# A change to a kernel

A Trainium2 kernel in raw Bass. Each change is traced through the code before it is run; then its result is given, and at the end why.

## The inputs

From the reference program:

~~~python
kernel_name = 'mk_gnn_ffn_d2_gnn_r8_d1d545'
~~~

The reference program's inputs, by name, type and shape:

~~~text
x: float32 [1024, 512]
src: int32 [17408]
dst: int32 [17408]
L0_gnn_Wq: float32 [512, 512]
L0_gnn_bq: float32 [512]
L0_gnn_Wk: float32 [512, 512]
L0_gnn_bk: float32 [512]
L0_gnn_Wv: float32 [512, 512]
L0_gnn_bv: float32 [512]
L0_ffn_gate_w: float32 [512, 8]
L0_ffn_gate_b: float32 [8]
L0_ffn_w1: float32 [8, 512, 256]
L0_ffn_b1: float32 [8, 256]
L0_ffn_w2: float32 [8, 256, 512]
L0_ffn_b2: float32 [8, 512]
L1_gnn_W1: float32 [512, 1024]
L1_gnn_b1: float32 [1024]
L1_gnn_W2: float32 [1024, 512]
L1_gnn_b2: float32 [512]
L1_gnn_eps: float32 [1]
L1_ffn_Wq: float32 [512, 512]
L1_ffn_bq: float32 [512]
L1_ffn_Wk: float32 [512, 512]
L1_ffn_bk: float32 [512]
L1_ffn_Wv: float32 [512, 512]
L1_ffn_bv: float32 [512]
L1_ffn_Wo: float32 [512, 512]
L1_ffn_bo: float32 [512]
L1_ffn_g1: float32 [512]
L1_ffn_beta1: float32 [512]
L1_ffn_g2: float32 [512]
L1_ffn_beta2: float32 [512]
L1_ffn_Wg: float32 [512, 8]
L1_ffn_bg: float32 [8]
L1_ffn_W1: float32 [8, 512, 256]
L1_ffn_b1: float32 [8, 256]
L1_ffn_W2: float32 [8, 256, 512]
L1_ffn_b2: float32 [8, 512]
~~~

## The kernel

This version passes the check below. Parts that the changes do not touch are left out, as marked.

~~~python
import concourse.bass as bass
from concourse import mybir
F32 = mybir.dt.float32
F32R = mybir.dt.float32r
F16 = mybir.dt.float16
I32 = mybir.dt.int32
U32 = mybir.dt.uint32
ALU = mybir.AluOpType
ACT = mybir.ActivationFunctionType
X_AXIS = mybir.AxisListType.X
Copy, Identity = ACT.Copy, ACT.Identity
P = 128
def ds(i, n=1):
    return bass.ds(i, n)
def build(nc, a, out, ctx):
    N, D = a["x"].shape
    NE = a["src"].shape[0]
    NT, KT = N // P, D // P
    HALF = N // 2
    EC = NE // P
    NEXP, _, HID = a["L0_ffn_w1"].shape
    HB = HID // P
    GB = a["L1_gnn_W1"].shape[1] // P
    NH, DH = 8, D // 8
    NEG = 1000000.0
    TABLES = 2
    FIRST = 4
    QUADS = EC // 4
    assert EC % 4 == 0 and HB == 2 and GB == 8 and NT == 8 and KT == 4
    place = [((nc.sbuf_base + 31) // 32) * 32]
    def const(name, shape, dt):
        size = 2 if dt == F16 else 4
        for s in shape[1:]:
            size *= s
        t = nc.alloc_sbuf_tensor_at(name, shape, dt, offset=place[0])
        place[0] += (size + 31) // 32 * 32
        return t
# ... lines 38 to 54 left out
    BVA = const("BVA", [P, 2, KT], F32)
# ... lines 56 to 68 left out
    denom = const("denom", [P, 4], F32)
    rden = const("rden", [P, 4], F32)
    RAW = const("RAW", [P, 4, D], F32)
    WH = const("WH", [P, 8, D], F32R)
    wl_offset = place[0]
    WL = const("WL", [P, 8, D], F32R)
    X = const("X", [P, NT, D], F32)
    A0 = place[0]
    K = 1024
    def f(t):
        return t.bitcast(F32)
    def arena(name, shape, dt, kb):
        return nc.alloc_sbuf_tensor_at(name, shape, dt, offset=A0 + int(kb * K))
    XTH = arena("XTH", [P, KT, N], F32R, 0)
    XTL = arena("XTL", [P, KT, N], F32R, 16)
    SR = arena("SR", [P, NT, N], F32, 0)
    QH = arena("QH", [P, KT, N], F32R, 32)
    QL = arena("QL", [P, KT, N], F32R, 48)
    KH = arena("KH", [P, KT, N], F32R, 64)
    KL = arena("KL", [P, KT, N], F32R, 80)
    VH = arena("VH", [P, NT, D], F32R, 96)
    VL = arena("VL", [P, NT, D], F32R, 112)
    XN0 = arena("XN0", [P, NT, D], F32, 96)
    zeros = arena("zeros", [P, 2048], F32, 112)
    CT = arena("CT", [P, 4, N], F32, 32)
    PEN = arena("PEN", [P, 2, N], F32, 48)
    SM = arena("SM", [P, 2, N], F32, 56)
    CT1 = arena("CT1", [P, 2, N], F32, 88)
    PR = arena("PR", [P, 2, N], F32, 64)
    PTH = arena("PTH", [P, 2, N], F32R, 72)
    PTL = arena("PTL", [P, 2, N], F32R, 80)
    src_i = arena("src_i", [P, EC], I32, 120)
    dst_i = arena("dst_i", [P, EC], I32, 121)
    junk = arena("junk", [P, 2, 4, P], F32, 122)
    src16 = arena("src16", [P, EC], F16, 128)
    dst16 = arena("dst16", [P, EC], F16, 128.5)
    key = arena("key", [P, EC], F32, 129)
    key_spare = arena("key_spare", [P, EC], F32, 130)
    multi = arena("multi", [P, EC], F32, 131)
    index = arena("index", [P, EC], U32, 132)
    count = arena("count", [P, EC], F32, 133)
    moved = arena("moved", [P, EC], F32, 134)
    XN = arena("XN", [P, NT, D], F32, 32)
    HF = arena("HF", [P, HB, N], F32, 48)
    HH = arena("HH", [P, 2, HB, N], F32R, 56)
    HL = arena("HL", [P, 2, HB, N], F32R, 72)
    cmp4 = arena("cmp4", [P, 2, NT, NEXP, NEXP], F32, 88)
    XNH = arena("XNH", [P, NT, D], F32R, 48)
    XNL = arena("XNL", [P, NT, D], F32R, 64)
    CG = arena("CG", [P, 2, N], F32, 80)
    CGH = arena("CGH", [P, 2, N], F32R, 88)
    CGL = arena("CGL", [P, 2, N], F32R, 96)
    MF = arena("MF", [P, 2, N], F32, 80)
    MH = arena("MH", [P, 4, N], F32R, 48)
    ML = arena("ML", [P, 4, N], F32R, 64)
    AQH = arena("AQH", [P, 2, N], F32R, 48)
    AQL = arena("AQL", [P, 2, N], F32R, 56)
    AK = arena("AK", [P, 2, 2, N], F32R, 64)
    AV = arena("AV", [P, 2, 2, NT, P], F32R, 88)
    APH = arena("APH", [P, NT, HALF], F32R, 104)
    APL = arena("APL", [P, NT, HALF], F32R, 120)
    AP_ = arena("AP_", [P, 4, N], F32, -16)
    CXH = WH[:, 4:6, :].rearrange("p a b -> p (a b)")
    CXL = WH[:, 6:8, :].rearrange("p a b -> p (a b)")
    VF = nc.alloc_sbuf_tensor_at("VF", [P, 2, HALF], F32, offset=wl_offset + 4 * D * 4)
    WO = [(WH[:, 3, :], WL[:, 3, :]), (WL[:, 6, :], WL[:, 7, :])]
    rows1 = arena("rows1", [P, 4, D], F32, 112)
    assert A0 + 136 * K <= nc.sbuf_usable_end, (A0, nc.sbuf_usable_end)
    PS = nc.alloc_psum_tensor("PS", [P, 8, 512], F32)
    def banks(b, n=2):
        return PS[:, b:b + n, :].rearrange("p a b -> p (a b)")
    tables = [nc.dram_tensor(f"edge_table{r}", (N * N + P, 1), F32, kind="Internal").ap() for r in range(TABLES)]
    counts_d = nc.dram_tensor("counts", (N, N), F32, kind="Internal").ap()
    x_d = nc.dram_tensor("x_saved", (P, NT * D), F32, kind="Internal").ap()
    def sem(name):
        return nc.alloc_semaphore(name)
    x_in, edges_in, cols0_in, cols_in = sem("x_in"), sem("edges_in"), sem("cols0_in"), sem("cols_in")
    row0_in, row0b_in, rows1_in = sem("row0_in"), sem("row0b_in"), sem("rows1_in")
    zeros_set, tables_clear = sem("zeros_set"), [sem(f"table{r}_clear") for r in range(TABLES)]
    setup = sem("setup")
    keys_cast, keys_dve = sem("keys_cast"), sem("keys_dve")
    keyrow_ps, keyrow_used = sem("keyrow_ps"), [sem(f"keyrow_used{i}") for i in range(2)]
    dedup_dve, edges_ready = sem("dedup_dve"), sem("edges_ready")
    scattered = [sem(f"scattered{r}") for r in range(TABLES)]
    raw_in = [sem(f"raw_in{s}") for s in range(4)]
    w_hi, w_ready = sem("w_hi"), sem("w_ready")
    gw_hi, gw_ready = sem("gw_hi"), sem("gw_ready")
    def stage_semaphores(stage, names, **rings):
        one = {n: sem(f"{stage}_{n}") for n in names.split()}
        more = {n: [sem(f"{stage}_{n}{i}") for i in range(k)] for n, k in rings.items()}
        return {**one, **more}
    LN = stage_semaphores("norm", "dve var root xn")
    TR = stage_semaphores("xt", "ps hi done")
    Q0 = stage_semaphores("qkv0", "ps hi v_ps v_hi v_done s_ps s_done bias", lo=2)
    A = stage_semaphores("att0", "summed penalty m1 m2 exp rden stored", c_in=2, t_ps=2, t_hi=2, t_lo=2, av_ps=2, done=2)
    M = stage_semaphores("moe", "lg_ps gate_dve shifted g_exp gates gt_ps gt g_ps acc h_ps hh hl y_ps", w2used=2, gelu=2, yfree=4)
    G = stage_semaphores("gnn", "hi lo eps diag chi clo ps rt_hi rt_lo h_ps mh y_ps featsum", c_in=2, relu=2, ml=2, yfree=4)
    B = stage_semaphores("att1", "bq scaled q_ps q_hi q_lo k_ps k_hi k_lo v_ps v_f vt_ps v_hi v_lo s_ps mx exp rden norm "
                         "cx_hi cx_lo y_ps yfree bias x_saved x_back", q_twice=2, t_ps=2, t_hi=2, t_lo=2, pv_ps=2)
    row0c_in = sem("row0c_in")
    F = stage_semaphores("fin", "g1 n1 g2 beta done out")
    wq = {0: a["L0_gnn_Wq"], 1: a["L1_ffn_Wq"]}
    wk = {0: a["L0_gnn_Wk"], 1: a["L1_ffn_Wk"]}
    def colblock(w, n):
        return w.rearrange("(k p) n -> p k n", p=P)[:, :, ds(n * P, P)]
    U_FFN0 = 12
    U_GNN = U_FFN0 + 4 * NEXP
    U_ATT = U_GNN + 2 * GB
    U_MOE1 = U_ATT + 16
    def raw3(s):
        return RAW[:, s, :].rearrange("p (k n) -> p k n", k=KT)
    def wblk(t, s, k):
        return t[:, s, k * P:(k + 1) * P]
    def three_pass(pe, outs, lh, ll, rh, rl, first, last):
        for lhs, rhs, j in ((lh, rh, 0), (lh, rl, 1), (ll, rh, 2)):
            for o, r in zip(outs, rhs):
                got = pe.matmul(o, lhs, r, start=first and j == 0, stop=last and j == 2)
        return got
    def halves(t, k):
        return [t[:, k, h * HALF:(h + 1) * HALF] for h in range(2)]
    block = ctx.enter_context(nc.Block())
    @block.sync
    def _(sp):
        def wait(s, value):
            sp.wait_ge(s, value)
            if not isinstance(value, int):
                sp.nop(nofuse=True)
        def load(u, dst_ap, src_ap, s, j):
            if j is None or j >= 4:
                wait(w_ready, u - 3)
            sp.dma_start(dst_ap, src_ap).then_inc(raw_in[s], 16)
# ... lines 200 to 203 left out
        for r in range(TABLES):
            sp.dma_start(tables[r][0:N * N, :].rearrange("(p c f) o -> p c (f o)", p=P, c=4),
                         zeros[:, :].unsqueeze(1).to_broadcast([P, 4, 2048])).then_inc(tables_clear[r], 16)
            sp.dma_start(tables[r][N * N:N * N + P, :], zeros[:, 0:1]).then_inc(tables_clear[r], 16)
        sp.dma_start(X[:, :, :], a["x"].rearrange("(t p) d -> p t d", p=P)).then_inc(x_in, 16)
        with nc.allow_non_contiguous_dma(reason="biases, one feature per partition"):
# ... lines 210 to 227 left out
        for m, n in enumerate(("L0_ffn_b2", "L1_ffn_b2")):
            sp.dma_start(b2[:, m, :], a[n]).then_inc(cols_in, 16)
        sp.dma_start(eps1[:, 0:1], a["L1_gnn_eps"].partition_broadcast(P)).then_inc(cols_in, 16)
        def moe_load(u0, w1, w2):
            def load_w1(e, u, s):
                for b in range(HB):
                    load(u + b, raw3((s + b) % 4),
                         w1[ds(e)].rearrange("a (k p) h -> p (a k) h", p=P)[:, :, b * P:(b + 1) * P], (s + b) % 4, None)
            def load_w2(e, u, s):
                for b in range(HB):
                    load(u + b, RAW[:, (s + b) % 4, :],
                         w2[ds(e)].rearrange("a (k p) h -> p (a k) h", p=P)[:, b, :], (s + b) % 4, None)
            if u0 != U_FFN0:
                load_w1(0, u0, 0)
            with sp.Fori(0, NEXP - 1) as m:
                load_w1(m + 1, u0 + 2 + 4 * m, 2)
                load_w2(m, u0 + 4 + 4 * m, 0)
            load_w2(NEXP - 1, u0 + 4 * NEXP - 2, 2)
        for b in range(HB):
            load(U_FFN0 + b, raw3(b), a["L0_ffn_w1"][0].rearrange("(k p) h -> p k h", p=P)[:, :, b * P:(b + 1) * P], b, None)
        for r in range(TABLES):
            wait(scattered[r], 8 * (EC - FIRST) + 16 * FIRST * (1 - r))
        def count_in(t):
            if t >= 2:
                wait(A["summed"], t - 1)
                if t >= 4:
                    wait(A["m2"], t - 3)
                    wait(A["stored"], 16 * (t - 3))
            sp.dma_start(CT[:, t % 4, :], tables[0][t * P * N:(t + 1) * P * N, :].rearrange("(p f) o -> p (f o)", p=P)).then_inc(A["c_in"][t % 2], 16)
            sp.dma_start(CT1[:, t % 2, :], tables[1][t * P * N:(t + 1) * P * N, :].rearrange("(p f) o -> p (f o)", p=P)).then_inc(A["c_in"][t % 2], 16)
        def count_out(t):
            wait(A["summed"], t + 1)
            sp.dma_start(counts_d[t * P:(t + 1) * P, :], CT[:, t % 4, :]).then_inc(A["stored"], 16)
        wait(Q0["s_done"], NT)
        for t in range(NT):
            if t >= 2:
                count_out(t - 2)
            count_in(t)
        for t in range(NT - 2, NT):
            count_out(t)
        moe_load(U_FFN0, a["L0_ffn_w1"], a["L0_ffn_w2"])
        wait(Q0["bias"], 1)
        sp.dma_start(row0[:, :], a["L1_gnn_b2"].partition_broadcast(P)).then_inc(row0b_in, 16)
        wait(A["stored"], 16 * NT)
        for par in range(2):
            wait(M["w2used"][par], NEXP // 2)
        def gcount_in(t, par):
            sp.dma_start(CG[:, par, :], counts_d[ds(t * P, P), :]).then_inc(G["c_in"][par], 16)
        gcount_in(0, 0)
        gcount_in(1, 1)
        with sp.Fori(0, NT // 2 - 1) as i:
            for par in range(2):
                wait(G["clo"], 2 * i + par + 1)
                gcount_in(2 * i + par + 2, par)
        with sp.Fori(0, 2) as g:
            for n in range(4):
                load(U_GNN + 8 * g + n, raw3(n), colblock(a["L1_gnn_W1"], 4 * g + n), n, None)
            for n in range(4):
                load(U_GNN + 8 * g + 4 + n, RAW[:, n, :], a["L1_gnn_W2"][ds((4 * g + n) * P, P), :], n, None)
        wait(G["featsum"], 1)
        sp.dma_start(row0[:, :], a["L1_ffn_bo"].partition_broadcast(P)).then_inc(row0c_in, 16)
        def att_load(hp, j):
            n = ("L1_ffn_Wk", "L1_ffn_Wq", "L1_ffn_Wv", "L1_ffn_Wo")[j]
            if j < 3:
                load(U_ATT + 4 * hp + j, raw3(j), colblock(a[n], hp), j, None)
            else:
                load(U_ATT + 4 * hp + j, RAW[:, j, :], a[n][hp * P:(hp + 1) * P, :], j, None)
        def queries_twice(hp, half):
            wait(B["q_lo"], 4 * hp + 2 * half + 2)
            q = slice(half * HALF, (half + 1) * HALF)
            for t in (AQH, AQL):
                sp.dma_start(f(t[DH:P, 0, q]), f(t[0:DH, 0, q])).then_inc(B["q_twice"][half], 16)
                sp.dma_start(f(t[0:DH, 1, q]), f(t[DH:P, 1, q])).then_inc(B["q_twice"][half], 16)
# ... lines 301 to 309 left out
        for hp in range(KT - 1):
# ... lines 311 to 315 left out
            queries_twice(hp + 1, 1)
        wait(B["t_ps"][1], 2 * NT * KT)
        sp.dma_start(X[:, :, :].rearrange("p t d -> p (t d)"), x_d[:, :]).then_inc(B["x_back"], 16)
        wait(B["y_ps"], NT * KT)
# ... lines 320 to 322 left out
        for t in range(NT):
            wait(F["done"], t + 1)
            sp.dma_start(out[t * P:(t + 1) * P, :], X[:, t, :]).then_inc(F["out"], 16)
        wait(F["out"], 16 * NT)
    @block.gpsimd
    def _(gp):
        def wait(s, value):
            gp.wait_ge(s, value)
            if not isinstance(value, int):
                gp.nop(nofuse=True)
        gp.memset(zeros[:, :], 0.0).then_inc(zeros_set, 1)
        gp.memset(ident[:, :], 0.0).then_inc(setup, 1)
        gp.memset(ident16[:, :], 0.0).then_inc(setup, 1)
        gp.memset(ident1024[:, :], 0.0).then_inc(setup, 1)
        gp.memset(earlier[:, :], 257.0).then_inc(setup, 1)
        gp.memset(lower[:, :, :], 1.0).then_inc(setup, 1)
        gp.memset(neg_col[:, :], NEG).then_inc(setup, 1)
        wait(setup, 6)
        for t, v in ((ident, 1.0), (ident16, 1.0), (ident1024, 1024.0)):
            gp.affine_select(out=t[:, :], in_=t[:, :], compare_op=ALU.not_equal, fill=v,
                             base=0, pattern=[[-1, P]], channel_multiplier=1).then_inc(setup, 1)
        gp.affine_select(out=earlier[:, :], in_=earlier[:, :], compare_op=ALU.is_gt, fill=1.0,
                         base=0, pattern=[[-1, P]], channel_multiplier=1).then_inc(setup, 1)
        gp.affine_select(out=lower[:, :, :], in_=lower[:, :, :], compare_op=ALU.is_gt, fill=0.0,
                         base=0, pattern=[[1, NEXP], [-1, NEXP]], channel_multiplier=0).then_inc(setup, 1)
        gp.iota(spare[:, :], pattern=[[0, 1]], base=N * N, channel_multiplier=1,
                allow_small_or_imprecise_dtypes=True).then_inc(setup, 1)
        into = [0] * FIRST + [c % TABLES for c in range(FIRST, EC)]
        chunk_starts = set(range(0, 10, 2)) | set(range(10, QUADS, 3))
        for q in range(QUADS):
            if q in chunk_starts:
                wait(edges_ready, q + 1)
            for c in range(4 * q, 4 * q + 4):
                r, turn = into[c], into[:c].count(into[c])
                if turn:
                    wait(scattered[r], 16 * turn)
                else:
                    wait(tables_clear[r], 32)
                gp.indirect_dma_start(
                    out=tables[r], out_offset=bass.IndirectOffsetOnAxis(ap=index[:, c:c + 1], axis=0),
                    in_=count[:, c:c + 1], in_offset=None, compute_op=ALU.add).then_inc(scattered[r], 16)
        def split(u, turn, raw, slot, scaled=None, wh=None, wl=None):
            wait(raw_in[raw], 16 * (turn + 1))
            if scaled is not None:
                gp.tensor_scalar(RAW[:, raw, :], RAW[:, raw, :], DH ** -0.5, None, ALU.mult).then_inc(B["scaled"], 1)
                wait(B["scaled"], scaled + 1)
            wh = WH[:, slot, :] if wh is None else wh
            wl = WL[:, slot, :] if wl is None else wl
            gp.tensor_copy(wh, RAW[:, raw, :]).then_inc(w_hi, 1)
            wait(w_hi, u + 1)
            gp.tensor_tensor(wl, RAW[:, raw, :], f(wh), ALU.subtract).then_inc(w_ready, 1)
        wait(w_ready, U_FFN0)
        wait(Q0["ps"], 8)
        for b in range(HB):
            split(U_FFN0 + b, U_FFN0 // 4, b, b)
        def moe_split(which, u0, skip_first):
            if not skip_first:
                for b in range(HB):
                    split(u0 + b, u0 // 4, b, b)
            def pair(half, par, last=False):
                m = 2 * half + par
                if not last:
                    wait(M["h_ps"], which * (HB * NEXP) + 2 * m)
                    for b in range(HB):
                        split(u0 + 2 + 4 * m + b, u0 // 4 + m, 2 + b, 2 * (1 - par) + b)
                wait(M["w2used"][par], which * (NEXP // 2) + half)
                for b in range(HB):
                    if last:
                        split(u0 + 4 * NEXP - 2 + b, u0 // 4 + NEXP - 1, 2 + b, 4 + 2 * par + b)
                    else:
                        split(u0 + 4 + 4 * m + b, u0 // 4 + 1 + m, b, 4 + 2 * par + b)
            with gp.Fori(0, NEXP // 2 - 1) as i:
                pair(i, 0)
                pair(i, 1)
            pair(NEXP // 2 - 1, 0)
            pair(NEXP // 2 - 1, 1, last=True)
        wait(Q0["v_ps"], NT)
        moe_split(0, U_FFN0, True)
        wait(M["h_ps"], 2 * NEXP)
        for par in range(2):
            wait(M["w2used"][par], NEXP // 2)
        with gp.Fori(0, 2) as g:
            wait(G["h_ps"], 4 * g)
            for n in range(4):
# ... lines 407 to 425 left out
        def normalise(i):
            wait(B["rden"], i + 1)
            gp.tensor_scalar(AP_[:, i % 4, :], AP_[:, i % 4, :], rden[:, i % 4:i % 4 + 1], None,
                             ALU.mult).then_inc(B["norm"], 1)
        for j in range(4):
# ... lines 431 to 447 left out
        wait(B["x_back"], 16)
        gp.tensor_tensor(X[:, :, :], X[:, :, :], rows1[:, 3, :].unsqueeze(1).to_broadcast([P, NT, D]),
                         ALU.add).then_inc(F["beta"], 1)
    @block.scalar
    def _(act):
        def wait(s, value):
            act.wait_ge(s, value)
            if not isinstance(value, int):
                act.nop(nofuse=True)
        def copy(dst, src, s, **kw):
            act.activation(dst, src, Copy, **kw).then_inc(s, 1)
        def root(turn):
            act.wait_ge(LN["var"], turn + 1)
            act.activation(rstd[:, :], ve[:, :], ACT.Sqrt).then_inc(LN["root"], 1)
        def transposed(turn):
            for t in range(NT):
                act.wait_ge(TR["ps"], NT * turn + t + 1)
                copy(XTH[:, :, t * P:(t + 1) * P], PS[:, t % 2, :].rearrange("p (k n) -> p k n", k=KT), TR["hi"])
        def w_hi_of(u, turn, raw, slot):
            act.wait_ge(raw_in[raw], 16 * (turn + 1))
            copy(WH[:, slot, :], RAW[:, raw, :], w_hi)
        root(0)
        for u in range(4):
            w_hi_of(u, 0, u, u)
        transposed(0)
        act.wait_ge(cols0_in, 32)
        with act.Fori(0, 2) as i:
            for j in range(4):
                n = 2 * i + j // 2
                dst, bias = ((QH, bq0), (KH, bk0))[j % 2]
                wait(Q0["ps"], 4 * i + j + 1)
                act.activation(dst[:, ds(n), :].rearrange("p a n -> p (a n)"), banks(2 * (j % 2)), Identity,
                               bias=bias[:, ds(n)]).then_inc(Q0["hi"], 1)
                act.wait_ge(raw_in[j], 16 * i + 32)
                copy(WH[:, ds(4 * i + j), :].rearrange("p a n -> p (a n)"), RAW[:, j, :], w_hi)
        for t in range(NT):
            act.wait_ge(Q0["v_ps"], t + 1)
            copy(VH[:, t, :], PS[:, t % 4, :], Q0["v_hi"])
        for t in range(NT):
            act.wait_ge(Q0["s_ps"], t + 1)
            copy(SR[:, t, :], banks(4 + 2 * (t % 2)), Q0["s_done"], scale=-D ** -0.5)
        def no_edge(half, par):
            t = 2 * half + par
            act.wait_ge(A["summed"], t + 1)
            if t >= 2:
                act.wait_ge(A["m2"], t - 1)
            act.activation(PEN[:, par, :], CT[:, t % 4, :], ACT.Relu, bias=neg_col[:, 0:1], scale=-NEG).then_inc(A["penalty"], 1)
        def softmax(half, par):
            t = 2 * half + par
            act.wait_ge(A["m2"], t + 1)
            act.wait_ge(A["t_ps"][par], half)
            act.activation(PR[:, par, :], SM[:, par, :], ACT.Exp, bias=neg_max[:, par:par + 1], scale=-1.0,
                           accum_out=denom[:, par:par + 1]).then_inc(A["exp"], 1)
        def p_hi(half, par):
            act.wait_ge(A["t_ps"][par], half + 1)
            act.wait_ge(A["av_ps"][par], half)
            copy(PTH[:, par, :], banks(4 + 2 * par), A["t_hi"][par])
        no_edge(0, 0)
        no_edge(0, 1)
        softmax(0, 0)
        softmax(0, 1)
        p_hi(0, 0)
        for i in range(NT // 2 - 1):
            no_edge(i + 1, 0)
            softmax(i + 1, 0)
            p_hi(i, 1)
            no_edge(i + 1, 1)
# ... lines 515 to 529 left out
            def hidden(half, par):
                e = 2 * half + par
                for b in range(HB):
                    act.wait_ge(M["h_ps"], which * (HB * NEXP) + 2 * e + b + 1)
                    wait(M["hl"], which * (HB * NEXP) + 2 * e)
                    act.activation(HF[:, b, :], banks(2 * b), ACT.Gelu,
                                   bias=b1[:, ds(2 * e + b)]).then_inc(M["gelu"][b], 1)
                    act.wait_ge(M["gelu"][b], which * NEXP + e + 1)
                    act.wait_ge(M["w2used"][par], which * (NEXP // 2) + half)
                    copy(HH[:, par, b, :], HF[:, b, :], M["hh"])
            def transposed_gates():
                act.wait_ge(M["gt_ps"], 2 * which + 2)
                copy(gatesT[0:NEXP, :], PS[0:NEXP, 4:6, :].rearrange("p a b -> p (a b)"), M["gt"])
# ... lines 543 to 573 left out
        def q_hi(hp, half, bank=7):
            act.wait_ge(B["q_ps"], 2 * hp + half + 1)
            for h in range(2):
                r = slice(h * DH, (h + 1) * DH)
                act.activation(AQH[r, h, half * HALF:(half + 1) * HALF], PS[r, bank, :], Identity,
                               bias=bq1s[r, hp:hp + 1]).then_inc(B["q_hi"], 1)
        def k_hi(hp, half, bank=7):
            act.wait_ge(B["k_ps"], 2 * hp + half + 1)
            for h in range(2):
                r = slice(h * DH, (h + 1) * DH)
                act.activation(AK[r, hp % 2, h, half * HALF:(half + 1) * HALF], PS[r, bank, :], Identity,
                               bias=bk1[r, hp:hp + 1]).then_inc(B["k_hi"], 1)
        def v_copy(hp, half, bank=7):
            act.wait_ge(B["v_ps"], 2 * hp + half + 1)
            copy(VF[:, half, :], PS[:, bank, :], B["v_f"])
        def v_hi(hp, half, bank=7):
            act.wait_ge(B["vt_ps"], 2 * hp + half + 1)
            copy(AV[:, hp % 2, :, 4 * half:4 * half + 4, 0:DH],
                 PS[:, bank, :].rearrange("p (t h c) -> p h t c", t=4, h=2), B["v_hi"])
        def head_exp(i):
            act.wait_ge(B["mx"], i + 1)
            if i >= 4:
                act.wait_ge(B["t_ps"][1], i - 3)
            act.activation(AP_[:, i % 4, :], banks(2 * (i % 2)), ACT.Exp, bias=neg_max[:, i % 4:i % 4 + 1],
                           accum_out=denom[:, i % 4:i % 4 + 1]).then_inc(B["exp"], 1)
        def head_hi(i):
            for half in range(2):
                if i >= 4:
                    act.wait_ge(B["pv_ps"][half], i // 4)
                act.wait_ge(B["t_ps"][half], i + 1)
                copy(APH[:, 4 * half:4 * half + 4, (i % 4) * P:(i % 4 + 1) * P],
                     PS[:, 4 + half, :].rearrange("p (k q) -> p k q", k=4), B["t_hi"][half])
        def context_hi(g):
            hp, c, h = g // 4, (g // 2) % 2, g % 2
            act.wait_ge(B["pv_ps"][1], g + 1)
            if hp:
                act.wait_ge(B["y_ps"], NT * (hp - 1) + 4 * c + 4)
            r = slice(h * DH, (h + 1) * DH)
            act.activation(CXH[r, c * HALF:(c + 1) * HALF], PS[0:DH, 6, :], Identity,
                           bias=BVA[0:DH, h, hp:hp + 1]).then_inc(B["cx_hi"], 1)
        for half in range(2):
            k_hi(0, half, 4 + half)
            q_hi(0, half, 6 + half)
        for half in range(2):
            v_copy(0, half, half)
        for half in range(2):
# ... lines 620 to 645 left out
    def _(v):
        def lo(dst, src, hi, s):
            v.tensor_tensor(dst, src, f(hi), ALU.subtract).then_inc(s, 1)
        def lo_biased(dst, src, bias, hi, s):
            v.scalar_tensor_tensor(out=dst, in0=src, scalar=bias, in1=f(hi), op0=ALU.add, op1=ALU.subtract).then_inc(s, 1)
        def norm_stats(turn, t, x):
            seen = turn * (2 * NT + 4) + 2 * t
            v.bn_stats(stats[:, t, :], x).then_inc(LN["dve"], 1)
            v.wait_ge(LN["dve"], seen + 1)
            v.bn_aggr(mv[:, t, :], stats[:, t, :]).then_inc(LN["dve"], 1)
        def norm_root(turn):
            done = turn * (2 * NT + 4) + 2 * NT
            v.wait_ge(LN["dve"], done)
            v.tensor_scalar(ve[:, :], mv[:, :, 1], 1e-5, None, ALU.add).then_inc(LN["var"], 1)
            v.wait_ge(LN["root"], turn + 1)
            v.reciprocal(inv[:, :], rstd[:, :]).then_inc(LN["dve"], 1)
            v.wait_ge(LN["dve"], done + 1)
            v.scalar_tensor_tensor(out=sq[:, :], in0=inv[:, :], scalar=-0.5, in1=inv[:, :],
                                   op0=ALU.mult, op1=ALU.mult).then_inc(LN["dve"], 1)
            v.wait_ge(LN["dve"], done + 2)
            v.tensor_tensor(ve[:, :], sq[:, :], ve[:, :], ALU.mult).then_inc(LN["dve"], 1)
            v.wait_ge(LN["dve"], done + 3)
            v.scalar_tensor_tensor(out=rstd[:, :], in0=ve[:, :], scalar=1.5, in1=inv[:, :],
                                   op0=ALU.add, op1=ALU.mult).then_inc(LN["dve"], 1)
            v.wait_ge(LN["dve"], done + 4)
        def normalise_rows(turn, src, dst):
            norm_root(turn)
            for t in range(NT):
                v.tensor_scalar(dst[:, t, :], src[:, t, :], mv[:, t, 0:1], rstd[:, t:t + 1],
                                ALU.subtract, ALU.mult).then_inc(LN["xn"], 1)
        def transposed(turn):
            for t in range(NT):
                v.wait_ge(TR["hi"], NT * turn + t + 1)
                lo(XTL[:, :, t * P:(t + 1) * P], PS[:, t % 2, :].rearrange("p (k n) -> p k n", k=KT),
                   XTH[:, :, t * P:(t + 1) * P], TR["done"])
        v.wait_ge(edges_in, 32)
        v.tensor_copy(src16[:, :], src_i[:, :]).then_inc(keys_cast, 1)
# ... lines 683 to 690 left out
        def quad(q, par, turn):
            v.wait_ge(keyrow_used[par], turn)
            v.wait_ge(keyrow_ps, q + 1)
            for c in range(4):
                got = v.scalar_tensor_tensor(out=junk[:, par, c, :], in0=PS[:, 6 + par, c * P:(c + 1) * P],
                                             scalar=key[:, ds(4 * q + c)], in1=earlier[:, :],
                                             op0=ALU.is_equal, op1=ALU.mult, accum_out=multi[:, ds(4 * q + c)])
            got.then_inc(keyrow_used[par], 1)
        def leaders(q, n, chunk, waits):
            for par, w in waits:
                v.wait_ge(keyrow_used[par], w)
            c = ds(4 * q, 4 * n)
            v.scalar_tensor_tensor(out=count[:, c], in0=multi[:, c], scalar=256.0, in1=multi[:, c],
                                   op0=ALU.is_lt, op1=ALU.mult).then_inc(dedup_dve, 1)
            v.scalar_tensor_tensor(out=moved[:, c], in0=multi[:, c], scalar=256.0, in1=key_spare[:, c],
                                   op0=ALU.is_lt, op1=ALU.mult).then_inc(dedup_dve, 1)
            v.wait_ge(dedup_dve, 2 * chunk + 2)
            v.tensor_scalar(index[:, c], moved[:, c], spare[:, 0:1], None, ALU.add).then_inc(edges_ready, n)
# ... lines 709 to 721 left out
            for j in range(4):
                n = 2 * i + j // 2
                first = 10 + 12 * i + 3 * j
                for c in range(3):
                    quad(first + c, (3 * j + c) % 2, 5 + 6 * i + (3 * j + c) // 2)
                leaders(first, 3, 5 + 4 * i + j, [(p, 6 * i + 5 + (3 * j + 3 + 1 - p) // 2) for p in range(2)])
                dst, hi_, bias = ((QL, QH, bq0), (KL, KH, bk0))[j % 2]
                v.wait_ge(Q0["hi"], 4 * i + j + 1)
                lo_biased(dst[:, ds(n), :].rearrange("p a n -> p (a n)"), banks(2 * (j % 2)), bias[:, ds(n)],
                          hi_[:, ds(n), :].rearrange("p a n -> p (a n)"), Q0["lo"][j % 2])
                v.wait_ge(w_hi, 4 * i + j + 5)
                lo(WL[:, ds(4 * i + j), :].rearrange("p a n -> p (a n)"), RAW[:, j, :],
                   WH[:, ds(4 * i + j), :].rearrange("p a n -> p (a n)"), w_ready)
        for r in range(TABLES):
            v.wait_ge(tables_clear[r], 32)
        for t in range(NT):
            v.wait_ge(Q0["v_hi"], t + 1)
            lo(VL[:, t, :], PS[:, t % 4, :], VH[:, t, :], Q0["v_done"])
        v.wait_ge(row0_in, 16)
        v.tensor_tensor(X[:, :, :], X[:, :, :], row0[:, :].unsqueeze(1).to_broadcast([P, NT, D]), ALU.add).then_inc(Q0["bias"], 1)
        v.wait_ge(Q0["bias"], 1)
        def mask(half, par):
            t = 2 * half + par
            v.wait_ge(A["c_in"][par], 32 * half + 32)
            v.tensor_tensor(CT[:, t % 4, :], CT[:, t % 4, :], CT1[:, par, :], ALU.add).then_inc(A["summed"], 1)
            v.wait_ge(A["summed"], t + 1)
            v.wait_ge(Q0["s_done"], NT)
            if t >= 2:
                v.wait_ge(A["exp"], t - 1)
            v.scalar_tensor_tensor(out=SM[:, par, :], in0=CT[:, t % 4, :], scalar=1.0, in1=SR[:, t, :],
                                   op0=ALU.min, op1=ALU.mult).then_inc(A["m1"], 1)
            v.wait_ge(A["m1"], t + 1)
            v.wait_ge(A["penalty"], t + 1)
            v.tensor_tensor_reduce(SM[:, par, :], PEN[:, par, :], SM[:, par, :], 1.0, 3.0e38, ALU.add, ALU.min,
                                   neg_max[:, par:par + 1]).then_inc(A["m2"], 1)
        def p_lo(half, par):
            v.wait_ge(A["done"][par], half)
            v.wait_ge(A["exp"], 2 * half + par + 1)
            v.reciprocal(rden[:, par:par + 1], denom[:, par:par + 1]).then_inc(A["rden"], 1)
            v.wait_ge(A["t_hi"][par], half + 1)
            lo(PTL[:, par, :], banks(4 + 2 * par), PTH[:, par, :], A["t_lo"][par])
        def residual(half, par):
            t = 2 * half + par
            v.wait_ge(A["av_ps"][par], half + 1)
            v.wait_ge(A["rden"], t + 1)
            x = X[:, ds(t), :].rearrange("p a n -> p (a n)")
            v.scalar_tensor_tensor(out=x, in0=PS[:, par, :], scalar=rden[:, par:par + 1], in1=x,
                                   op0=ALU.mult, op1=ALU.add).then_inc(A["done"][par], 1)
            v.wait_ge(A["done"][par], half + 1)
            norm_stats(1, t, x)
        mask(0, 0)
# ... lines 773 to 783 left out
        residual(NT // 2 - 1, 1)
        v.wait_ge(A["done"][0], NT // 2)
        v.wait_ge(A["done"][1], NT // 2)
        def moe(turn, which, acc):
            transposed(turn)
# ... lines 789 to 793 left out
            def own(ins):
                ins.then_inc(M["gate_dve"], 1)
                steps[0] += 1
# ... lines 797 to 802 left out
            def wide(t):
                return t.unsqueeze(2).to_broadcast([P, NT, NEXP])
# ... lines 805 to 832 left out
            def hidden(half, par):
                e = 2 * half + par
                for b in range(HB):
                    v.wait_ge(M["hh"], which * (HB * NEXP) + 2 * e + b + 1)
                    lo(HL[:, par, b, :], HF[:, b, :], HH[:, par, b, :], M["hl"])
            def outputs(half, par, last=False):
                m = 2 * half + par
                for t in range(NT):
                    if t < NT - 1:
                        v.wait_ge(M["y_ps"], which * ((NT - 1) * NEXP) + (NT - 1) * m + t + 1)
                    else:
                        v.wait_ge(M["w2used"][par], which * (NEXP // 2) + half + 1)
                    v.scalar_tensor_tensor(out=acc[:, t, :], in0=PS[:, 4 + t % 4, :], scalar=gates[:, t, ds(m)],
                                           in1=acc[:, t, :], op0=ALU.mult, op1=ALU.add).then_inc(M["yfree"][t % 4], 1)
                    if last:
                        v.wait_ge(M["yfree"][t % 4], which * (2 * NEXP) + 2 * m + t // 4 + 1)
                        norm_stats((2, 5)[which], t, acc[:, t, :])
# ... lines 850 to 863 left out
            for b in range(4):
                v.wait_ge(M["yfree"][b], which * (2 * NEXP) + 2 * NEXP)
        v.wait_ge(A["stored"], 16 * NT)
        normalise_rows(1, X, XN)
        moe(1, 0, X)
# ... lines 869 to 872 left out
        def diagonal(t):
            v.wait_ge(G["c_in"][t % 2], 16 * (t // 2) + 16)
            c = CG[:, t % 2, t * P:(t + 1) * P]
            v.scalar_tensor_tensor(out=c, in0=ident[:, :], scalar=eps1[:, 1:2], in1=c,
                                   op0=ALU.mult, op1=ALU.add).then_inc(G["diag"], 1)
# ... lines 878 to 913 left out
        def q_lo(hp, half, bank=7):
            q = slice(half * HALF, (half + 1) * HALF)
            for h in range(2):
                r = slice(h * DH, (h + 1) * DH)
                v.wait_ge(B["q_hi"], 4 * hp + 2 * half + h + 1)
                lo_biased(AQL[r, h, q], PS[r, bank, :], bq1s[r, hp:hp + 1], AQH[r, h, q], B["q_lo"])
        def k_lo(hp, half, bank=7):
            q = slice(half * HALF, (half + 1) * HALF)
            for h in range(2):
                r, other = slice(h * DH, (h + 1) * DH), slice((1 - h) * DH, (2 - h) * DH)
                v.wait_ge(B["k_hi"], 4 * hp + 2 * half + h + 1)
                lo_biased(AK[other, hp % 2, h, q], PS[r, bank, :], bk1[r, hp:hp + 1], AK[r, hp % 2, h, q], B["k_lo"])
        def v_lo(hp, half, bank=7):
            v.wait_ge(B["v_hi"], 2 * hp + half + 1)
            t = slice(4 * half, 4 * half + 4)
            lo(AV[:, hp % 2, :, t, DH:P], PS[:, bank, :].rearrange("p (t h c) -> p h t c", t=4, h=2),
               AV[:, hp % 2, :, t, 0:DH], B["v_lo"])
        def maximum(i):
            v.wait_ge(B["s_ps"], i + 1)
            v.tensor_reduce(out=neg_max[:, i % 4:i % 4 + 1], in_=banks(2 * (i % 2)), axis=X_AXIS, op=ALU.max,
                            negate=True).then_inc(B["mx"], 1)
        def denominator(i):
            v.wait_ge(B["exp"], i + 1)
            v.reciprocal(rden[:, i % 4:i % 4 + 1], denom[:, i % 4:i % 4 + 1]).then_inc(B["rden"], 1)
        def head_lo(i):
            for half in range(2):
                v.wait_ge(B["t_hi"][half], i + 1)
                block_ = (slice(None), slice(4 * half, 4 * half + 4), slice((i % 4) * P, (i % 4 + 1) * P))
                lo(APL[block_], PS[:, 4 + half, :].rearrange("p (k q) -> p k q", k=4), APH[block_], B["t_lo"][half])
        def context_lo(g):
            hp, c, h = g // 4, (g // 2) % 2, g % 2
            v.wait_ge(B["cx_hi"], g + 1)
            q, r = slice(c * HALF, (c + 1) * HALF), slice(h * DH, (h + 1) * DH)
            lo_biased(CXL[r, q], PS[0:DH, 6, :], BVA[0:DH, h, hp:hp + 1], CXH[r, q], B["cx_lo"])
            v.wait_ge(B["cx_lo"], 2 * g + 1)
            v.tensor_tensor(CXL[r, q], PS[DH:P, 6, :], f(CXL[r, q]), ALU.add).then_inc(B["cx_lo"], 1)
        def output(hp, t, bank=7):
            v.wait_ge(B["y_ps"], NT * hp + t + 1)
            v.tensor_tensor(XN[:, t, :], XN[:, t, :], PS[:, bank, :], ALU.add).then_inc(B["yfree"], 1)
        for half in range(2):
            k_lo(0, half, 4 + half)
            q_lo(0, half, 6 + half)
        for half in range(2):
# ... lines 957 to 990 left out
        def scaled_rows(turn, g, g_done, add, b_done, dst):
            norm_root(turn)
            for t in range(NT):
                v.scalar_tensor_tensor(out=XN[:, t, :], in0=XN[:, t, :], scalar=mv[:, t, 0:1], in1=rows1[:, g, :],
                                       op0=ALU.subtract, op1=ALU.mult).then_inc(g_done, 1)
                if t:
                    v.wait_ge(g_done, t)
                    v.scalar_tensor_tensor(out=dst[:, t - 1, :], in0=XN[:, t - 1, :], scalar=rstd[:, t - 1:t], in1=add(t - 1),
                                           op0=ALU.mult, op1=ALU.add).then_inc(b_done, 1)
            v.wait_ge(g_done, NT)
            v.scalar_tensor_tensor(out=dst[:, NT - 1, :], in0=XN[:, NT - 1, :], scalar=rstd[:, NT - 1:NT], in1=add(NT - 1),
                                   op0=ALU.mult, op1=ALU.add).then_inc(b_done, 1)
# ... lines 1003 to 1005 left out
        v.wait_ge(F["beta"], 1)
        scaled_rows(5, 2, F["g2"], lambda t: X[:, t, :], F["done"], X)
    @block.tensor
    def _(pe):
        def transposes(turn, src, ready, before):
            for t in range(NT):
                pe.wait_ge(ready, before + t + 1)
                if t >= 2:
                    pe.wait_ge(TR["done"], NT * turn + t - 1)
                for k in range(KT):
                    got = pe.transpose(PS[:, t % 2, k * P:(k + 1) * P], src[:, t, k * P:(k + 1) * P], ident[:, :])
                got.then_inc(TR["ps"], 1)
        def two_banks(b):
            return [PS[:, b, :], PS[:, b + 1, :]]
        def columns(b, slot, th=XTH, tl=XTL):
            for k in range(KT):
                got = three_pass(pe, two_banks(b), wblk(WH, slot, k), wblk(WL, slot, k), halves(th, k), halves(tl, k),
                                 k == 0, k == KT - 1)
            return got
        pe.wait_ge(setup, 12)
        pe.wait_ge(keys_cast, 2)
        def quad(q, par, turn):
            pe.wait_ge(keyrow_used[par], turn)
            for c in range(4):
                o = PS[:, 6 + par, c * P:(c + 1) * P]
                pe.matmul(o, src16[:, ds(4 * q + c)].to_broadcast([P, P]), ident1024[:, :], start=True, stop=False)
                got = pe.matmul(o, dst16[:, ds(4 * q + c)].to_broadcast([P, P]), ident16[:, :], start=False, stop=True)
            got.then_inc(keyrow_ps, 1)
# ... lines 1034 to 1036 left out
        transposes(0, XN0, LN["xn"], 0)
        pe.wait_ge(TR["done"], NT * 1)
        with pe.Fori(0, 2) as i:
            for j in range(4):
# ... lines 1041 to 1046 left out
        for par in range(2):
# ... lines 1048 to 1056 left out
        for par in range(2):
# ... lines 1058 to 1066 left out
        def p_transposes(half, par):
            pe.wait_ge(A["exp"], 2 * half + par + 1)
            pe.wait_ge(A["t_lo"][par], half)
            for k in range(NT):
                got = pe.transpose(banks(4 + 2 * par)[:, k * P:(k + 1) * P], PR[:, par, k * P:(k + 1) * P], ident[:, :])
            got.then_inc(A["t_ps"][par], 1)
        def values(half, par):
            pe.wait_ge(A["t_lo"][par], half + 1)
            pe.wait_ge(A["done"][par], half)
            for k in range(NT):
                got = three_pass(pe, [PS[:, par, :]], PTH[:, par, k * P:(k + 1) * P], PTL[:, par, k * P:(k + 1) * P],
                                 [VH[:, k, :]], [VL[:, k, :]], k == 0, k == NT - 1)
            got.then_inc(A["av_ps"][par], 1)
        pe.wait_ge(Q0["s_done"], NT)
        pe.wait_ge(Q0["v_done"], NT)
# ... lines 1082 to 1090 left out
        def moe(turn, which, ready, before, u0):
            transposes(turn, XN, ready, before)
            pe.wait_ge(TR["done"], NT * (turn + 1))
            if which == 0:
                pe.wait_ge(gw_ready, 1)
# ... lines 1096 to 1111 left out
            def hidden(half, par, first=False):
                e = 2 * half + par
                for b in range(HB):
                    pe.wait_ge(w_ready, u0 + 1 + b if first else u0 + 4 * e - 1 + b)
                    pe.wait_ge(M["gelu"][b], which * NEXP + e)
                    columns(2 * b, 2 * par + b).then_inc(M["h_ps"], 1)
# ... lines 1118 to 1179 left out
        def project(slot, half, bank):
            q = slice(half * HALF, (half + 1) * HALF)
            for k in range(KT):
                got = three_pass(pe, [PS[:, bank, :]], wblk(WH, slot, k), wblk(WL, slot, k), [XTH[:, k, q]], [XTL[:, k, q]],
                                 k == 0, k == KT - 1)
            return got
        def project_k(hp, half, bank=7):
            pe.wait_ge(w_ready, U_ATT + 4 * hp + 1)
            project(0, half, bank).then_inc(B["k_ps"], 1)
        def project_q(hp, half, bank=7):
            pe.wait_ge(w_ready, U_ATT + 4 * hp + 2)
            project(1, half, bank).then_inc(B["q_ps"], 1)
        def project_v(hp, half, bank=7):
            pe.wait_ge(w_ready, U_ATT + 4 * hp + 3)
            project(2, half, bank).then_inc(B["v_ps"], 1)
        def transpose_v(hp, half, bank=7):
            pe.wait_ge(B["v_f"], 2 * hp + half + 1)
            for t in range(4):
                got = pe.transpose(PS[:, bank, t * P:(t + 1) * P], VF[:, half, t * P:(t + 1) * P], ident[:, :])
            got.then_inc(B["vt_ps"], 1)
        def head_scores(i):
            hp, m = i // (2 * NT), i % (2 * NT)
            h, t = (m // 4) % 2, 4 * (m // 8) + m % 4
            if i >= 2:
                pe.wait_ge(B["exp"], i - 1)
            if m == 0:
                pe.wait_ge(B["k_lo"], 4 * hp + 4)
# ... lines 1207 to 1214 left out
        def head_transposes(i):
            pe.wait_ge(B["norm"], i + 1)
            for half in range(2):
                if i:
                    pe.wait_ge(B["t_lo"][half], i)
                for k in range(4):
                    c = 4 * half + k
                    got = pe.transpose(PS[:, 4 + half, k * P:(k + 1) * P], AP_[:, i % 4, c * P:(c + 1) * P], ident[:, :])
                got.then_inc(B["t_ps"][half], 1)
        def head_values(g, half):
            hp, h = g // 4, g % 2
            if half == 0:
                if h == 0 and g % 4 == 0:
                    pe.wait_ge(B["v_lo"], 2 * hp + 2)
                if g:
                    pe.wait_ge(B["cx_lo"], 2 * g)
            pe.wait_ge(B["t_lo"][half], 4 * g + 4)
            for k in range(4 * half, 4 * half + 4):
                if k:
# ... lines 1234 to 1238 left out
        def output(hp, t, bank=7):
            if t == 0:
                pe.wait_ge(w_ready, U_ATT + 4 * hp + 4)
            pe.wait_ge(B["cx_lo"], 8 * hp + 4 * (t // 4) + 4)
            q = slice(t * P, (t + 1) * P)
            three_pass(pe, [PS[:, bank, :]], CXH[:, q], CXL[:, q], [WO[hp % 2][0]], [WO[hp % 2][1]],
                       True, True).then_inc(B["y_ps"], 1)
        for half in range(2):
            pe.wait_ge(TR["done"], NT * 2 + 4 * half + 4)
            project_k(0, half, 4 + half)
            project_q(0, half, 6 + half)
        for half in range(2):
            project_v(0, half, half)
        for half in range(2):
# ... lines 1253 to 1323 left out
_INS = ["x", "src", "dst"] + ["L0_gnn_" + n for n in ("Wq", "bq", "Wk", "bk", "Wv", "bv")] + \
# ... lines 1325 to 1328 left out
def kernel(**inputs):
# ... lines 1330 to 1335 left out
    for name in _INS:
        array = np.ascontiguousarray(inputs[name])
        arrays["in_" + name] = array
        aps[name] = nc.dram_tensor("in_" + name, array.shape, mybir.dt.from_np(array.dtype), kind="ExternalInput").ap()
    out = nc.dram_tensor("out_0", (1024, 512), F32, kind="ExternalOutput").ap()
# ... lines 1341 to 1345 left out
~~~

## The check

Each version is built for the chip and then run in the instruction-level simulator with its race detector on. The run must end, and the outputs must be finite and agree with the reference within bounds. A version can fail by a data race, a semaphore race, a deadlock, NaN or inf, wrong values, a read of memory that it has not written, or a refusal by the build. The simulator fills memory that was never written with NaN and refuses most reads of bytes that still belong to an earlier tile.

## Change 1, to the kernel above

~~~diff
--- before.py
+++ after.py
@@ -93,7 +93,6 @@
     CT = arena("CT", [P, 4, N], F32, 32)
     PEN = arena("PEN", [P, 2, N], F32, 48)
     SM = arena("SM", [P, 2, N], F32, 56)
-    CT1 = arena("CT1", [P, 2, N], F32, 88)
     PR = arena("PR", [P, 2, N], F32, 64)
     PTH = arena("PTH", [P, 2, N], F32R, 72)
     PTL = arena("PTL", [P, 2, N], F32R, 80)
@@ -248,22 +247,19 @@
         for r in range(TABLES):
             wait(scattered[r], 8 * (EC - FIRST) + 16 * FIRST * (1 - r))
         def count_in(t):
-            if t >= 2:
-                wait(A["summed"], t - 1)
-                if t >= 4:
-                    wait(A["m2"], t - 3)
-                    wait(A["stored"], 16 * (t - 3))
+            if t >= 4:
+                wait(A["m2"], t - 3)
+                wait(A["stored"], 16 * (t - 3))
             sp.dma_start(CT[:, t % 4, :], tables[0][t * P * N:(t + 1) * P * N, :].rearrange("(p f) o -> p (f o)", p=P)).then_inc(A["c_in"][t % 2], 16)
-            sp.dma_start(CT1[:, t % 2, :], tables[1][t * P * N:(t + 1) * P * N, :].rearrange("(p f) o -> p (f o)", p=P)).then_inc(A["c_in"][t % 2], 16)
         def count_out(t):
-            wait(A["summed"], t + 1)
+            wait(A["summed"], 16 * (t + 1))
             sp.dma_start(counts_d[t * P:(t + 1) * P, :], CT[:, t % 4, :]).then_inc(A["stored"], 16)
         wait(Q0["s_done"], NT)
         for t in range(NT):
-            if t >= 2:
-                count_out(t - 2)
+            if t >= 4:
+                count_out(t - 4)
             count_in(t)
-        for t in range(NT - 2, NT):
+        for t in range(NT - 4, NT):
             count_out(t)
         moe_load(U_FFN0, a["L0_ffn_w1"], a["L0_ffn_w2"])
         wait(Q0["bias"], 1)
@@ -375,6 +371,9 @@
         wait(Q0["ps"], 8)
         for b in range(HB):
             split(U_FFN0 + b, U_FFN0 // 4, b, b)
+        for t in range(NT):
+            wait(A["c_in"][t % 2], 16 * (t // 2) + 16)
+            gp.dma_start(CT[:, t % 4, :], tables[1][t * P * N:(t + 1) * P * N, :].rearrange("(p f) o -> p (f o)", p=P), accum_op=ALU.add).then_inc(A["summed"], 16)
         def moe_split(which, u0, skip_first):
             if not skip_first:
                 for b in range(HB):
@@ -488,7 +487,7 @@
             copy(SR[:, t, :], banks(4 + 2 * (t % 2)), Q0["s_done"], scale=-D ** -0.5)
         def no_edge(half, par):
             t = 2 * half + par
-            act.wait_ge(A["summed"], t + 1)
+            act.wait_ge(A["summed"], 16 * (t + 1))
             if t >= 2:
                 act.wait_ge(A["m2"], t - 1)
             act.activation(PEN[:, par, :], CT[:, t % 4, :], ACT.Relu, bias=neg_col[:, 0:1], scale=-NEG).then_inc(A["penalty"], 1)
@@ -742,9 +741,7 @@
         v.wait_ge(Q0["bias"], 1)
         def mask(half, par):
             t = 2 * half + par
-            v.wait_ge(A["c_in"][par], 32 * half + 32)
-            v.tensor_tensor(CT[:, t % 4, :], CT[:, t % 4, :], CT1[:, par, :], ALU.add).then_inc(A["summed"], 1)
-            v.wait_ge(A["summed"], t + 1)
+            v.wait_ge(A["summed"], 16 * (t + 1))
             v.wait_ge(Q0["s_done"], NT)
             if t >= 2:
                 v.wait_ge(A["exp"], t - 1)
~~~

### Trace

1. The hunks, in order.
- Arena: `CT1` (88 KiB) is removed.
- SP `count_in`: the wait `A["summed"], t - 1` and the load of `tables[1]` into `CT1` go. `A["c_in"][t % 2]` now gains 16 per tile instead of 32.
- SP `count_out`: waits for `A["summed"]` at `16 * (t + 1)`.
- SP loop: `count_out(t - 4)` for t >= 4, tail from `NT - 4`.
- GpSimd: a new loop of 8 accumulating DMAs from `tables[1]` into `CT[:, t % 4, :]`. Each waits on `A["c_in"][t % 2]` at `16 * (t // 2) + 16` and increments `A["summed"]` by 16.
- ScalarE `no_edge`: waits for `A["summed"]` at `16 * (t + 1)`.
- VectorE `mask`: the wait on `c_in` and the add of `CT1` go, and it waits for `A["summed"]` at `16 * (t + 1)`.

2. Is the new instruction legal? It is `gp.dma_start(..., accum_op=ALU.add)`, with a DRAM source of shape [128, 1024] and an SBUF destination, both F32. The Trainium skill, "DMA: Bandwidth & Descriptors", states that accumulation during a DMA belongs to the software path issued from GpSimd, and this one is issued there. The increment of 16 suits a DMA. Space shrinks. No printed line still names `CT1`; lines 515 to 529 and 773 to 783 are left out.

3. SP loop by hand, NT = 8. After `wait(Q0["s_done"], NT)`:
- t=0: load CT slot 0, `c_in[0]` +16, no wait.
- t=1: load slot 1, `c_in[1]` +16, no wait.
- t=2: load slot 2, `c_in[0]` +16, no wait.
- t=3: load slot 3, `c_in[1]` +16, no wait.
- t=4: `count_out(0)` waits `summed >= 16`; `count_in(4)` waits `m2 >= 1` and `stored >= 16`, then loads slot 0.
- t=7: `count_out(3)` waits `summed >= 64`; `count_in(7)` waits `m2 >= 4` and `stored >= 64`, then loads slot 3.
- Tail: `count_out(4..7)` wait for 80, 96, 112, 128.

4. What did the removed wait do? In the passing code `count_in(2)` began with `wait(A["summed"], 1)`. VectorE raised `summed` after `v.wait_ge(A["c_in"][0], 32)`, so both loads of tile 0 had landed and been waited for before tile 2 touched `c_in[0]`. Each `c_in` semaphore carried one tile at a time. That wait is gone, and the remaining waits sit under `if t >= 4`.

5. Can `c_in[0] >= 16` be met by increments other than tile 0's? Tiles 0 and 2 are issued on SP with only the issue of tile 1 between them, and both increment `A["c_in"][0]`. GpSimd at t=0 runs `wait(A["c_in"][0], 16)`. Each load spans 128 partitions, so each runs on 16 engines that post +1 independently. The same skill page warns that two DMAs in flight on one semaphore can fill a count of 16 with the later DMA's early completions, and that completion is not first-in first-out per issuing engine. A count of 16 can thus be 15 from tile 0 and 1 from tile 2, among other mixes. Nothing orders tile 2's increments after GpSimd's wait: SP has no wait between t=0 and t=3. The same holds for `c_in[1]` with tiles 1 and 3 and GpSimd's wait at t=1. This is a wait that different increments can meet, and it is present on every schedule.

6. Consequence for the data. With the wait of step 5 met early, the accumulate into `CT[:, 0, :]` can read and write slot 0 while SP's load of that slot is still landing. This follows from the ambiguous wait and comes after it.

7. Later `c_in` values. At t=2 GpSimd waits `c_in[0] >= 32`. Tile 4 is loaded only after `summed >= 16`, `stored >= 16` and `m2 >= 1`. These tie to GpSimd's t=0 DMA, not to its wait at t=2, so tile 4's increment is not ordered after that wait; whether it follows the increments that the wait counts is not traced here.

8. Is `summed` itself unambiguous? GpSimd issues the accumulate for t=0 after `c_in[0] >= 16`, then t=1 after `c_in[1] >= 16`, t=2 after `c_in[0] >= 32`, t=3 after `c_in[1] >= 32`. No wait on `summed` lies between them, so four DMAs can be in flight on `A["summed"]`. The waits `act.wait_ge(A["summed"], 16)`, `v.wait_ge(A["summed"], 16)` and SP's `wait(A["summed"], 16)` can be met by a mix of tiles 0 to 3. This is a second semaphore race, met after the first because these DMAs are issued behind the `c_in` waits. Reads of `CT[:, 0, :]` by `no_edge`, `mask` and `count_out` then lack a sound order against the accumulate.

9. Who writes `tables[1]` before GpSimd reads it? The scatters increment `scattered[1]`. SP waits for the final value `8 * (EC - FIRST)` before any `count_in`, and GpSimd's read follows a wait on `c_in`, which SP's later loads raise. Any increment of `c_in` therefore implies that the scatters have landed.

10. Reuse of slot 0 at t=4. The earlier users are the accumulate, `no_edge(0,0)`, `mask(0,0)` and `count_out(0)`. `m2 >= 1` follows `A["penalty"] >= 1` and `A["m1"] >= 1`, which covers both engine reads. `stored >= 16` covers the store: `count_out(0)` is the only store issued at that point, since `count_out(1)` comes at t=5, after this wait. At t=5 `stored >= 32` meets exactly two issued stores. The `stored` counts are exact under the new loop order.

11. Is there a cycle of waits? GpSimd reaches the new loop after `wait(Q0["ps"], 8)` and two `split` calls, whose `raw_in` loads SP issues before `wait(scattered[r], ...)`. The loop needs `c_in`, which needs `Q0["s_done"]` at 8. ScalarE raises that from `Q0["s_ps"]`, and the printed lines show no dependence on GpSimd work after the loop; the TensorE lines 1041 to 1066 are left out. At t=4 GpSimd needs `c_in[0] >= 48`, which needs `m2 >= 1`; `mask(0,0)` needs `summed >= 16`, supplied at t=0. At t=7 it needs `c_in[1] >= 64`, so `m2 >= 4`; `mask(1,1)` needs `summed >= 64`, `exp >= 2` and `penalty >= 4`, all from tiles up to 3. The order of the calls in the left-out lines cannot be traced. `moe_split` starts after the loop and waits for weights that SP loads after `count_out(7)`, whose `summed >= 128` the loop supplies. The printed lines give no cycle.

12. Totals. `c_in[par]` ends at 64, matching `16 * (7 // 2) + 16 = 64`. `summed` ends at 128 and `stored` at 128, which equals `16 * NT` in the later waits. The sum of both tables in CT is the same value as before when the order holds.

13. Weighing. The build should accept the accumulate. The first fault in program order is the wait `wait(A["c_in"][0], 16)` on GpSimd with tiles 0 and 2 both in flight on that semaphore (step 5). The shared `summed` count (step 8) comes next. The unordered accesses to CT (steps 6 and 8) are consequences of those waits and rank below them. The forecast is a failure by a semaphore race on `A["c_in"]`, with `A["summed"]` as the next one of the same kind.

Verdict before the run: it fails with a semaphore race (chance of passing: 4 in 100).

### Result

The version failed with a semaphore race.

~~~text
SemaphoreRace: Pool (I-1155) waits for semaphore $152 att0_c_in0 >= 16, which can be met by SP (I-193) (incremented it to 16) and also by SP (I-195) (incremented it to 32): on hardware the wait may pass after either.
~~~

## Trying a fix

Step 5 found this: I-1155 is GpSimd's wait for `att0_c_in0` >= 16; I-193 and I-195 are the loads of tiles 0 and 2. Each load must follow its semaphore's previous load, without new semaphores. Step 8's slip on `A["summed"]` needs the same ordering between accumulates.

~~~diff
--- before.py
+++ after.py
@@ -248,4 +248,6 @@
             wait(scattered[r], 8 * (EC - FIRST) + 16 * FIRST * (1 - r))
         def count_in(t):
+            if t >= 2:
+                wait(A["c_in"][t % 2], 16 * (t // 2))
             if t >= 4:
                 wait(A["m2"], t - 3)
@@ -374,4 +376,6 @@
         for t in range(NT):
             wait(A["c_in"][t % 2], 16 * (t // 2) + 16)
+            if t:
+                wait(A["summed"], 16 * t)
             gp.dma_start(CT[:, t % 4, :], tables[1][t * P * N:(t + 1) * P * N, :].rearrange("(p f) o -> p (f o)", p=P), accum_op=ALU.add).then_inc(A["summed"], 16)
         def moe_split(which, u0, skip_first):
~~~

Each load now follows the increments of the earlier load on its semaphore, and each accumulate follows the previous accumulate's 16. Every count is therefore complete before another DMA can add to it, and the totals stay 64 and 128. The new waits look only backwards, so they add no cycle. What remains is a fault in left-out lines or in the accumulating DMA that the first message hid; a pass is likely. Chance of passing: 86 in 100.

The patched version passed the check.

The run confirms that with the two backward waits together the one reported race is gone and the check finds no other race, deadlock or wrong value; the detector had reported nothing on `A["summed"]`. It tested neither hunk alone, so the `A["summed"]` hunk is not proven by itself, and nothing ran on a chip. This is a cure that keeps the accumulating DMA. It gives up overlap: accumulates go one at a time, and at most two tile loads are in flight.

## Why change 1 failed

The deciding rule, from the Trainium skill's "DMA: Bandwidth & Descriptors", is that two DMAs in flight can fill one count together. Between DMAs, an increment that a wait does not count is safe only when it is ordered after that wait or after the increments that the wait counted. Before, `count_out(t - 2)` and `wait(A["summed"], t - 1)` supplied that order. A chip would be exposed (not run): a load's write landing inside an accumulate is lost.

The trace in hindsight. Step 5 decided it, with the right semaphore, value and cause.

Step 2 is false in "Space shrinks": `CT1` lay at 88 to 96 KiB, inside `KL` (80 to 96 KiB), and the bound stays `A0 + 136 * K`.

Step 4 named one lost guard; the move from `count_out(t - 2)` to `count_out(t - 4)` removed a second wait for `summed >= 1` before tile 2.

Step 11 rested on left-out lines. The patched version keeps those waits, adds two, and ends in the simulator; its build accepts the accumulating DMA. The message does not report the `summed` race of step 8; it stands on the code, and the patched version orders it.

To carry over. When a change removes or delays a wait between DMA issues, count how many DMAs can then be in flight on each semaphore. Check that any increment a wait does not count is ordered after that wait or after the increments it counted. For a ring of four slots, one semaphore per slot is one way to get that order, and a wait for the semaphore's earlier DMA before each new issue is another, for the loads and for the accumulating DMAs behind them. A single wait for the full total of all the DMAs in flight is also safe, since it leaves none of their increments uncounted.
